# A change to a kernel

A Trainium2 kernel in raw Bass. Each change is traced through the code before it is run; then its result is given, and at the end why.

## The inputs

From the reference program:

~~~python
kernel_name = 'mk_audio_tower_d1_tok_audfeat768_r4_da238d'
~~~

The reference program's inputs, by name, type and shape:

~~~text
x: float32 [64, 256, 192]
L0_tok_W_w: float32 [192, 192]
L0_tok_W_b: float32 [192]
L0_tok_b: float32 [192]
L0_tok_V_w: float32 [1, 192]
L0_tok_V_b: float32 [1]
L0_tok_P_w: float32 [192, 192]
L0_tok_P_b: float32 [192]
L0_attn_basis_w: float32 [64, 192]
L0_attn_core: float32 [64, 64]
L0_attn_head_residual: float32 [12, 64, 64]
L0_attn_value_w: float32 [192, 192]
L0_attn_value_b: float32 [192]
L0_ffn_gate_weight: float32 [8, 192]
L0_ffn_gate_bias: float32 [8]
L0_ffn_w1: float32 [8, 128, 192]
L0_ffn_w2: float32 [8, 192, 128]
L0_ffn_w3: float32 [8, 128, 192]
L0_ffn_sw1: float32 [128, 192]
L0_ffn_sw2: float32 [192, 128]
L0_ffn_sw3: float32 [128, 192]
~~~

## The kernel

This version passes the check below. Parts that the changes do not touch are left out, as marked.

~~~python
import numpy as np
import concourse.bass as bass
from concourse import mybir
from contextlib import ExitStack
F32 = mybir.dt.float32
F16 = mybir.dt.float16
I32 = mybir.dt.int32
ALU = mybir.AluOpType
ACT = mybir.ActivationFunctionType
AX = mybir.AxisListType
B, S, D = 64, 256, 192
PL, STRIDE = 4, 2
P = (S - PL) // STRIDE + 1
NH, R = 12, 64
HD = D // NH
HV = HD + 1
U = 4
NU = NH // U
UW = U * P
NP = NH // 2
QW = NP * P
E, TOPK, G = 8, 2, 4
I = 128
NE = E + 1
CUT = D + 1 - 128
SHIFT = 2.0 ** 15
TB = 4
NG = B // TB
LAST = B + 15
KT = D // 2
LAG = 4
RING = 3
HEADS_MADE, ATTN_SPLIT, HEADS_SPLIT = 1, 2, 3
LOADS = {6: "w2", 8: "w3", 10: "w1"}
CHUNKS = {9: ("w2", 0), 10: ("w2", 1), 11: ("w2", 2), 12: ("w3", 0), 13: ("w3", 1), 14: ("w3", 2),
          15: ("w1", 0), 16: ("w1", 1), 17: ("w1", 2)}
FFN_MAX, FFN_ROW, FFN_TOP, FFN_ALL, FFN_SCALES = 18, 19, 20, 21, 22
HI_SPLITS = {23: ("w2", 0), 24: ("w2", 1), 25: ("w2", 2)}
HI_SPLITS.update({26 + m: ("w3", m) for m in range(6)})
HI_SPLITS.update({32 + m: ("w1", m) for m in range(6)})
LO_SPLITS = {24: ("w2", 0), 25: ("w2", 1), 26: ("w2", 2)}
LO_SPLITS.update({27 + m: ("w3", m) for m in range(4)})
LO_SPLITS.update({33 + m: ("w1", m) for m in range(4)})
OVERWRITES = {18: 3, 27: 7, 45: 11}
def on(n):
    return 0 <= n < B
def upto(n):
    return min(n, B - 1) + 1
def walk(step):
    for it in range(LAST):
        step(it)
def windows(x):
    return bass.AP(tensor=x.tensor, offset=0, ap=[[S * D, B], [STRIDE * D, P + 1], [1, PL * D]])
def audio_tower(nc, x, x_t, w_tok, b_tok, v_tok, vb_tok, p_tok, attn_w, attn_vb, core, head_res,
                gate_w, gate_b, w1, w3, w2, eye, out):
    with ExitStack() as ctx:
        def sb(name, shape, dt=F32):
            return ctx.enter_context(nc.sbuf_tensor(name, shape, dt))
        def bank(name, n=1):
            return ctx.enter_context(nc.psum_tensor(name, [128, n * 512], F32))
        def sem(name):
            return ctx.enter_context(nc.semaphore(name))
        w_tok_s = sb("w_tok_s", [128, 2, D])
        v_tok_s = sb("v_tok_s", [128, D])
        vb_s = sb("vb_s", [128, 1])
        p_tok_s = sb("p_tok_s", [128, 2, D])
        value_b = sb("value_b", [128, D])
        gate_bias = sb("gate_bias", [128, E])
        eye_s = sb("eye_s", [128, 128])
        eye16 = sb("eye16", [128, 128], F16)
        AW = 128 + D
        attn_hi = sb("attn_hi", [128, 3, AW], F16)
        attn_lo = sb("attn_lo", [128, 2, AW], F16)
        gate_hl = sb("gate_hl", [128, 3, 2, E], F16)
        w1_hi = sb("w1_hi", [128, 3, NE * I], F16)
        w1_lo = sb("w1_lo", [128, 2, NE * I], F16)
        w3_hi = sb("w3_hi", [128, 3, NE * I], F16)
        w3_lo = sb("w3_lo", [128, 2, NE * I], F16)
        w2_hi = sb("w2_hi", [128, NE, D], F16)
        w2_lo = sb("w2_lo", [128, NE, D], F16)
        head_hi = sb("head_hi", [128, NP, 128], F16)
        head_lo = sb("head_lo", [128, NP, 128], F16)
        stage = sb("stage", [128, 64 * 53])
        gate_raw = sb("gate_raw", [128, 3, E])
        head_raw = stage[:, 0:NH * R].rearrange("p (h s) -> p h s", h=NH)
        core_raw = stage[:, NH * 128:NH * 128 + R]
        b_tok_s = stage[:, NH * 128 + 256:NH * 128 + 256 + D]
        head_sum = stage[:, NH * 128 + 128:NH * 128 + 128 + R]
        NSC = 7
        BASIS, VALUE, GATE, HEADS, W1, W3, W2 = range(NSC)
        amax = sb("amax", [128, NSC])
        amax_all = sb("amax_all", [128, NSC])
        amax_ffn = sb("amax_ffn", [128, 9])
        amax_row = sb("amax_row", [1, 3 * 128])
        amax_top = sb("amax_top", [4, 1])
        amax_top_ffn = sb("amax_top_ffn", [1, 3])
        amax_diag = sb("amax_diag", [4, 4])
        ones_row = sb("ones_row", [4, 128])
        power = sb("power", [128, NSC])
        inverse = sb("inverse", [128, NSC])
        exp_scale = sb("exp_scale", [128, 1])
# ... lines 102 to 146 left out
        FW = 3 * NE * I
# ... lines 148 to 152 left out
        GW = TB * P
# ... lines 154 to 172 left out
        s = {n: sem(n) for n in (
            "tok_params", "attn_params", "head_params", "w1_params", "w3_params", "w2_params",
            "amax_part", "amaxT_psum", "amax_diag", "amax_psum", "ffn_amax", "ffn_rows", "ffn_top", "ffn_all", "prep", "consts", "tok_ready", "attn_ready", "heads_ready", "ffn_scaled",
            "ffn_hi", "ffn_lo",
            "xT_in0", "xT_in1", "wins_in0", "wins_in1", "shifted0", "shifted1",
# ... lines 178 to 194 left out
            def load_tokens(n):
                if on(n):
                    if n >= 2:
                        sp.wait_ge(s["tok_psum"], n - 1)
                    sp.dma_start(xT[0:KT, n % 2, :, :],
                                 x_t[n, :, :].rearrange("(t p) q -> p t q", t=2)
                                 ).then_inc(s[f"xT_in{n % 2}"], 16)
            def load_frames(n):
                if on(n):
                    if n >= 2:
                        sp.wait_ge(s["half_done"], n - 1)
                    sp.dma_start(wins[:, n % 2, :, :].rearrange("p l d -> p (l d)"),
                                 windows(x)[n, :, :]).then_inc(s[f"wins_in{n % 2}"], 16)
            def shift_scores(n):
                if on(n):
                    sp.wait_ge(s["score_done"], n + 1)
                    sp.dma_start(score[0:P, n % 2, 2:4], score[1:128, n % 2, 0:2]).then_inc(s[f"shifted{n % 2}"], 16)
            def spread_latent(n):
                if on(n):
                    sp.wait_ge(s["lat_hi"], n + 1)
                    sp.dma_start(lat_b[0:R, n % RING, :], lat_a[0:R, n % RING, :]).then_inc(s[f"lat_b{n % RING}"], 16)
            def spread_hi(n):
                if on(n):
                    sp.wait_ge(s["q_hi"], NU * (n + 1))
                    for r in (0, R):
                        for c in (0, 1):
                            sp.dma_start(q_a[r:r + R, n % RING, c * QW:(c + 1) * QW],
                                         q_pair[c * R:(c + 1) * R, n % 2, :]).then_inc(s[f"spread{n % RING}"], 16)
            def spread_lo(n):
                if on(n):
                    sp.wait_ge(s["q_lo"], NU * (n + 1))
                    for c in (0, 1):
                        sp.dma_start(q_b[0:R, n % RING, c * QW:(c + 1) * QW],
                                     q_lows[c * R:(c + 1) * R, n % 2, :]).then_inc(s[f"spread{n % RING}"], 16)
            def spread_max(n):
                if on(n):
                    sp.wait_ge(s["maxT_copied"], n + 1)
                    sp.dma_start(q_b[R:R + 2, n % RING, :].rearrange("r (h n) -> r h n", h=NH),
                                 max_hlT[:, n % 2, :]).then_inc(s[f"max_rows{n % RING}"], 16)
# ... lines 234 to 279 left out
        def _(pool):
            for m, (place, value) in enumerate((
# ... lines 282 to 284 left out
                    (ones_row[:], 1.0))):
                pool.memset(place, value).then_inc(s["consts"], 1)
                pool.wait_ge(s["consts"], m + 1)
            def weigh(n):
                if on(n):
                    pool.wait_ge(s["win_exp"], n + 1)
                    pool.wait_ge(s[f"wins_in{n % 2}"], 16 * (n // 2 + 1))
                    pool.tensor_tensor(wins[0:P, n % 2, :, :], wins[0:P, n % 2, :, :],
                                       win_e[:, n % 2, :].unsqueeze(2).to_broadcast([P, PL, D]),
                                       ALU.mult).then_inc(s["prod_done"], 1)
            def halve(n):
                if on(n):
                    pool.wait_ge(s["prod_done"], n + 1)
                    if n >= 1:
                        pool.wait_ge(s["pooled_done"], n)
                    pool.tensor_tensor(half[:], wins[0:P, n % 2, 0:2, :], wins[0:P, n % 2, 2:4, :],
                                       ALU.add).then_inc(s["half_done"], 1)
            def pool_up(n):
                if on(n):
                    pool.wait_ge(s["half_done"], n + 1)
                    if n >= 2:
                        pool.wait_ge(s["pooledT_psum"], n - 1)
                    pool.tensor_tensor(pooled[:, n % 2, 0:D], half[:, 0, :], half[:, 1, :],
                                       ALU.add).then_inc(s["pooled_done"], 1)
            def both(n):
                return 0 <= n < B + LAG
            def variance(n):
                if both(n):
                    pool.wait_ge(s["mv1"], upto(n))
                    if n >= LAG:
                        pool.wait_ge(s["mv2"], n - LAG + 1)
                    pool.tensor_tensor(vpe[:], mv[:, n % 2, :, 1], eps[0:P, :].to_broadcast([P, 2]),
                                       ALU.add).then_inc(s["vpe_done"], 1)
# ... lines 318 to 327 left out
            def first_shift(n):
                if on(n):
                    pool.wait_ge(s["rstd_done"], n + 1)
                    pool.tensor_scalar(shift[:, n % 2, 0:1], mv[:, n % 2, 0, 0:1], rstd[:, n % 2, 0:1], -1.0,
                                       ALU.mult, ALU.mult).then_inc(s["shift1"], 1)
            def second_shift(n):
                if LAG <= n < B + LAG:
                    pool.wait_ge(s["rstd_done"], n + 1)
                    pool.tensor_scalar(shift[:, n % 2, 1:2], mv[:, n % 2, 1, 0:1], rstd[:, n % 2, 1:2], -1.0,
                                       ALU.mult, ALU.mult).then_inc(s["shift2"], 1)
            def first_hi(n):
                if on(n):
                    pool.wait_ge(s["xn1"], n + 1)
                    if n >= 2:
                        pool.wait_ge(s["z1T_psum"], n - 1)
                    pool.tensor_copy(z1[:, n % 2, 0:D], xn1[:, n % 2, :]).then_inc(s["z1_hi"], 1)
            def first_lo(n):
                if on(n):
                    pool.wait_ge(s["z1_hi"], n + 1)
                    pool.tensor_tensor(z1[:, n % 2, D:2 * D], xn1[:, n % 2, :], z1[:, n % 2, 0:D],
                                       ALU.subtract).then_inc(s["z1_done"], 1)
            def second_lo(n):
                if on(n):
                    pool.wait_ge(s["xn2"], n + 1)
                    pool.wait_ge(s["z2_hi"], n + 1)
                    pool.tensor_tensor(z2[:, n % 2, D:2 * D], xn2[:, n % 2, :], z2[:, n % 2, 0:D],
                                       ALU.subtract).then_inc(s["z2_done"], 1)
# ... lines 355 to 372 left out
            def inner_los(n, half_):
                pool.wait_ge(s["inner_hi_done"], n + 1)
                if not isinstance(n, int) or n >= 2:
                    pool.wait_ge(s["y_psum"], n - 1)
                pool.tensor_tensor(inner_lo[:, half_, :], inner[:, half_, :], inner_hi[:, half_, :],
                                   ALU.subtract).then_inc(s["inner_lo_done"], 1)
# ... lines 379 to 385 left out
            def tanh(n):
                if on(n):
                    act.wait_ge(s["tok_psum"], n + 1)
                    act.activation(tok_bank[:, 0:2 * D], tok_bank[:, 0:2 * D], ACT.Tanh).then_inc(s["tanh_done"], 1)
# ... lines 390 to 397 left out
            def copy_pooledT(n):
                if on(n):
                    act.wait_ge(s["pooledT_psum"], n + 1)
                    if n >= 2:
                        act.wait_ge(s["h_psum"], n - 1)
                    act.activation(pooledT[:, n % 2, :], pool_bank[:, 0:2 * P],
                                   ACT.Copy).then_inc(s["pooledT_copied"], 1)
            def copy_h(n):
                if on(n):
                    act.wait_ge(s["h_psum"], n + 1)
                    act.wait_ge(s["win_r_done"], n + 1)
                    act.activation(res[:, n, :], pool_bank[0:P, 0:D], ACT.Copy,
                                   scale=win_r[:, n % 2, :]).then_inc(s["h_copied"], 1)
            def first_norm(n):
                if on(n):
                    act.wait_ge(s["shift1"], n + 1)
                    if n >= 2:
                        act.wait_ge(s["z1_done"], n - 1)
                    act.activation(xn1[:, n % 2, :], res[:, n, :], ACT.Identity, bias=shift[:, n % 2, 0:1],
                                   scale=rstd[:, n % 2, 0:1]).then_inc(s["xn1"], 1)
# ... lines 418 to 425 left out
            def latent_low_rows(n):
                if on(n):
                    act.wait_ge(s["lat_psum"], n + 1)
                    if n >= 2:
                        act.wait_ge(s["max_psum"], NU * (n - 1))
                    act.activation(lat_d[R:128, n % 2, P:2 * P], lat_bank[R:128, 0:P], ACT.Copy)
            def latent_high_rows(n):
                if on(n):
                    act.activation(lat_d[0:R, n % 2, 0:P], lat_bank[0:R, 0:P], ACT.Copy)
            def latent_again(n):
                if on(n):
                    if n >= RING:
                        act.wait_ge(s["s_psum"], NU * (n - RING + 1))
                    act.activation(lat_a[0:R, n % RING, :], lat_bank[0:R, 0:P], ACT.Copy).then_inc(s["lat_hi"], 1)
            def query_hi(u, n):
                if on(n):
                    act.wait_ge(s["q_psum"], NU * n + u + 1)
                    if n >= 2 and u == 0:
                        act.wait_ge(s[f"spread{(n - 2) % RING}"], 16 * 6 * ((n - 2) // RING + 1))
                    act.activation(q_pair[:, n % 2, u * 2 * P:(u + 1) * 2 * P], q_bank[:, 0:2 * P],
                                   ACT.Copy).then_inc(s["q_hi"], 1)
            def copy_maxT(n):
                if on(n):
                    act.wait_ge(s["maxT_psum"], n + 1)
                    if n >= 2:
                        act.wait_ge(s[f"max_rows{(n - 2) % RING}"], 16 * ((n - 2) // RING + 1))
                    act.activation(max_hlT[:, n % 2, :], lat16[0:2 * NH, 0:P], ACT.Copy).then_inc(s["maxT_copied"], 1)
# ... lines 453 to 461 left out
            def copy_ctxT(n):
                if on(n):
                    act.wait_ge(s["ctx_psum"], NU * (n + 1))
                    if n >= 2:
                        act.wait_ge(s["att_psum"], n - 1)
                    act.activation(ctxT[:, n % 2, :], ctx_bank[:, 0:NU * P], ACT.Copy).then_inc(s["ctxT_copied"], 1)
            def second_norm(n):
                if on(n):
                    act.wait_ge(s["shift2"], n + 1)
                    if n >= 2:
                        act.wait_ge(s["z2_done"], n - 1)
                    act.activation(xn2[:, n % 2, :], res[:, n, :], ACT.Identity, bias=shift[:, (n + LAG) % 2, 1:2],
                                   scale=rstd[:, (n + LAG) % 2, 1:2]).then_inc(s["xn2"], 1)
            def second_hi(n):
                if on(n):
                    act.wait_ge(s["shift2"], n + 1)
                    if n >= 2:
                        act.wait_ge(s["z2T_psum"], n - 1)
                    act.activation(z2[:, n % 2, 0:D], res[:, n, :], ACT.Identity, bias=shift[:, (n + LAG) % 2, 1:2],
                                   scale=rstd[:, (n + LAG) % 2, 1:2]).then_inc(s["z2_hi"], 1)
# ... lines 482 to 502 left out
                window_exp(it - 2)
                exps(2, it - 9)
                query_hi(1, it - 7)
                copy_z2T(it - 13)
                copy_ctxT(it - 9)
                copy_pooledT(it - 4)
                copy_z1T(it - 6)
                if it in HI_SPLITS:
                    name, m = HI_SPLITS[it]
                    act.wait_ge(s["ffn_scaled"], 1)
                    if name == "w2":
                        act.activation(w2_hi[:, 3 * m:3 * m + 3, :], w2_raw[:, 3 * m:3 * m + 3, :], ACT.Copy,
                                       scale=inverse[:, W2:W2 + 1]).then_inc(s["ffn_hi"], 1)
                    else:
                        (c, raw, hi, lo), tile = ffn[name], m // 2
                        cols = slice(m % 2 * FW // 6, (m % 2 + 1) * FW // 6)
                        act.activation(hi[:, tile, cols], raw[:, tile, cols], ACT.Copy,
                                       scale=inverse[:, c:c + 1]).then_inc(s["ffn_hi"], 1)
            walk(step)
            act.wait_ge(s["logits_copied"], B)
            act.activation(logits[:], logits[:], ACT.Tanh, scale=gate_scale[0:P, :]).then_inc(s["gate_tanh"], 1)
            def silus(n, half_):
                act.wait_ge(s["h1_psum"], n + 1)
                if not isinstance(n, int) or n >= 2:
                    act.wait_ge(s["inner_done"], n - 1)
                act.activation(silu[:, half_, :], banks[half_][:, 0:TB * P], ACT.Silu,
                               scale=power[:, W1:W1 + 1]).then_inc(s["silu_done"], 1)
            def inner_his(n, half_):
                act.wait_ge(s["inner_done"], n + 1)
                if not isinstance(n, int) or n >= 2:
                    act.wait_ge(s["y_psum"], n - 1)
                act.activation(inner_hi[:, half_, :], inner[:, half_, :], ACT.Copy).then_inc(s["inner_hi_done"], 1)
            for m in range(2):
                silus(m, m)
                inner_his(m, m)
            with act.Fori(1, NE * NG // 2) as q:
                for m in range(2):
                    silus(2 * q + m, m)
                    inner_his(2 * q + m, m)
        @block.vector
        def _(dve):
            prepared = [0]
            def link(ins):
                prepared[0] += 1
                ins.then_inc(s["prep"], 1)
                dve.wait_ge(s["prep"], prepared[0])
            def scale_of(c0, c1):
                link(dve.tensor_scalar(amax_all[:, c0:c1], amax_all[:, c0:c1], 2.0 ** -100, None, ALU.max))
                link(dve.tensor_scalar(power[:, c0:c1].bitcast(I32), amax_all[:, c0:c1].bitcast(I32),
                                       0x7F800000, None, ALU.bitwise_and))
                link(dve.reciprocal(inverse[:, c0:c1], power[:, c0:c1]))
            def split(hi, lo, raw, lo_raw, hi_part, c):
                link(dve.tensor_scalar(hi, raw, inverse[:, c:c + 1], None, ALU.mult))
                link(dve.scalar_tensor_tensor(lo, lo_raw, inverse[:, c:c + 1], hi_part, ALU.mult, ALU.subtract))
            link(dve.memset(ctx_bank[:, :], 0.0))
            dve.wait_ge(s["tok_params"], 16 * 5)
            link(dve.tensor_copy(eye16[:], eye_s[:]))
            dve.tensor_tensor(w_tok_s[96:128, 1, :], w_tok_s[96:128, 1, :], b_tok_s[96:128, :],
                              ALU.add).then_inc(s["tok_ready"], 1)
            def biggest(c, src, axis):
                return dve.tensor_reduce(amax[:, c:c + 1], src, axis, ALU.max, apply_absolute_value=True)
            def make_heads():
                dve.wait_ge(s["head_params"], 16 * 2)
                link(dve.tensor_reduce(head_sum, head_raw.rearrange("p h s -> p s h"), AX.X, ALU.add))
                link(dve.tensor_tensor(core_raw, core_raw, head_sum, ALU.subtract))
                link(dve.tensor_scalar(core_raw, core_raw, 1.0 / NH, None, ALU.mult))
                link(dve.tensor_tensor(head_raw, head_raw, core_raw.unsqueeze(1).to_broadcast([128, NH, R]),
                                       ALU.add))
                dve.wait_ge(s["attn_params"], 16 * 5)
                link(biggest(BASIS, attn_raw[:, 0:2, 0:128], AX.XY))
                link(biggest(VALUE, attn_raw[:, 0:2, 128:AW], AX.XY))
                link(biggest(GATE, gate_raw[:, 0:2, :], AX.XY))
                biggest(HEADS, head_raw, AX.XY).then_inc(s["amax_part"], 1)
            def spread_amax():
                dve.wait_ge(s["amaxT_psum"], 1)
                link(dve.tensor_reduce(amax_top[:], s_bank[0:4, 0:128], AX.X, ALU.max))
                link(dve.tensor_scalar(amax_top[:], amax_top[:], 2.0 ** -100, None, ALU.max))
                link(dve.tensor_scalar(amax_top[:].bitcast(I32), amax_top[:].bitcast(I32), 0x7F800000, None,
                                       ALU.bitwise_and))
                dve.tensor_tensor(amax_diag[:], eye_s[0:4, 0:4], amax_top[:].to_broadcast([4, 4]),
                                  ALU.mult).then_inc(s["amax_diag"], 1)
            def split_attn():
                dve.wait_ge(s["amax_psum"], 1)
                link(dve.tensor_copy(power[:, 0:4], s_bank[:, 128:132]))
                link(dve.reciprocal(inverse[:, 0:4], power[:, 0:4]))
                split(attn_hi[:, :, 0:128], attn_lo[:, :, 0:128], attn_raw[:, :, 0:128],
                      attn_raw[:, 0:2, 0:128], attn_hi[:, 0:2, 0:128], BASIS)
                split(attn_hi[:, :, 128:AW], attn_lo[:, :, 128:AW], attn_raw[:, :, 128:AW],
                      attn_raw[:, 0:2, 128:AW], attn_hi[:, 0:2, 128:AW], VALUE)
                link(dve.memset(gate_hl[:, 2, 1, :], 0.0))
                split(gate_hl[:, :, 0, :], gate_hl[:, 0:2, 1, :], gate_raw[:], gate_raw[:, 0:2, :],
                      gate_hl[:, 0:2, 0, :], GATE)
                dve.tensor_scalar(gate_scale[:], power[:, GATE:GATE + 1], 0.5, None,
                                  ALU.mult).then_inc(s["attn_ready"], 1)
            def split_heads():
                pair_raw = head_raw.rearrange("p (q a) s -> p q (a s)", a=2)
                split(head_hi[:], head_lo[:], pair_raw, pair_raw, head_hi[:], HEADS)
                link(dve.tensor_tensor(exp_scale[:], power[:, BASIS:BASIS + 1], power[:, BASIS:BASIS + 1], ALU.mult))
                link(dve.tensor_tensor(exp_scale[:], exp_scale[:], power[:, HEADS:HEADS + 1], ALU.mult))
                dve.tensor_scalar(exp_scale[:], exp_scale[:], R ** -0.5, None, ALU.mult).then_inc(s["heads_ready"], 1)
            def measure(name, m):
                dve.wait_ge(s[f"{name}_params"], 16)
                if name == "w2":
                    src, c = w2_raw[:, 3 * m:3 * m + 3, :], W2
                else:
                    src, c = ffn[name][1][:, 0:2, m * FW // 9:(m + 1) * FW // 9], ffn[name][0]
                col = 3 * (c - W1) + m
                dve.tensor_reduce(amax_ffn[:, col:col + 1], src, AX.XY, ALU.max,
                                  apply_absolute_value=True).then_inc(s["ffn_amax"], 1)
            def join_amax():
                dve.wait_ge(s["ffn_amax"], 9)
                dve.tensor_reduce(amax[:, W1:NSC], amax_ffn[:].rearrange("p (k c) -> p k c", c=3), AX.X,
                                  ALU.max).then_inc(s["ffn_amax"], 1)
            def top_amax():
                dve.wait_ge(s["ffn_rows"], 16)
                dve.tensor_reduce(amax_top_ffn[:], amax_row[:].rearrange("o (p c) -> o c p", c=3), AX.X,
                                  ALU.max).then_inc(s["ffn_top"], 1)
            def scale_ffn():
                dve.wait_ge(s["ffn_all"], 16)
                scale_of(W1, NSC)
                link(dve.tensor_scalar(inner_scale[:], inverse[:, W1:W1 + 1], 0.25, None, ALU.mult))
                link(dve.tensor_tensor(down_scale[:], power[:, W1:W1 + 1], power[:, W3:W3 + 1], ALU.mult))
                link(dve.tensor_tensor(down_scale[:], down_scale[:], power[:, W2:W2 + 1], ALU.mult))
                dve.tensor_scalar(down_scale[:], down_scale[:], 4.0, None, ALU.mult).then_inc(s["ffn_scaled"], 1)
            def split_lo(name, m):
                dve.wait_ge(s["ffn_hi"], sorted(HI_SPLITS).index([i for i in HI_SPLITS if HI_SPLITS[i] == (name, m)][0]) + 1)
                if name == "w2":
                    part = slice(3 * m, 3 * m + 3)
                    dve.scalar_tensor_tensor(w2_lo[:, part, :], w2_raw[:, part, :], inverse[:, W2:W2 + 1], w2_hi[:, part, :],
                                             ALU.mult, ALU.subtract).then_inc(s["ffn_lo"], 1)
                else:
                    (c, raw, hi, lo), tile = ffn[name], m // 2
                    cols = slice(m % 2 * FW // 6, (m % 2 + 1) * FW // 6)
                    dve.scalar_tensor_tensor(lo[:, tile, cols], raw[:, tile, cols], inverse[:, c:c + 1],
                                             hi[:, tile, cols], ALU.mult, ALU.subtract).then_inc(s["ffn_lo"], 1)
            def score_token(c, n):
                if on(n):
# ... lines 640 to 648 left out
            def window_max(n):
                if on(n):
                    dve.wait_ge(s[f"shifted{n % 2}"], 16 * (n // 2 + 1))
                    dve.tensor_reduce(win_top[:, n % 2, :], score[0:P, n % 2, :], AX.X, ALU.max,
                                      negate=True).then_inc(s["win_max_done"], 1)
# ... lines 654 to 660 left out
            def window_recip(n):
                if on(n):
                    dve.wait_ge(s["win_z_done"], n + 1)
                    if n >= 2:
                        dve.wait_ge(s["h_copied"], n - 1)
                    dve.reciprocal(win_r[:, n % 2, :], pooled[:, n % 2, D:D + 1]).then_inc(s["win_r_done"], 1)
            def first_stats(n):
                if on(n):
                    dve.wait_ge(s["h_copied"], n + 1)
                    if n >= 1:
                        dve.wait_ge(s["mv1"], n)
                    dve.bn_stats(stats[:, 0, :], res[:, n, :]).then_inc(s["stats1"], 1)
            def first_mean(n):
                if on(n):
                    dve.wait_ge(s["stats1"], n + 1)
                    if n >= 2:
                        dve.wait_ge(s["shift1"], n - 1)
                    dve.bn_aggr(mv[:, n % 2, 0, :], stats[:, 0, :]).then_inc(s["mv1"], 1)
            def latent_lo(n):
                if on(n):
                    dve.wait_ge(s["lat_hi"], n + 1)
                    dve.tensor_tensor(lat_a[R:128, n % RING, :], lat_bank[R:128, 0:P], lat_d[R:128, n % 2, P:2 * P],
                                      ALU.subtract).then_inc(s["lat_lo"], 1)
# ... lines 684 to 692 left out
            def query_lo(u, n):
                if on(n):
                    dve.wait_ge(s["q_hi"], NU * n + u + 1)
                    cols = slice(u * 2 * P, (u + 1) * 2 * P)
                    dve.tensor_tensor(q_lows[:, n % 2, cols], q_bank[:, 0:2 * P], q_pair[:, n % 2, cols],
                                      ALU.subtract).then_inc(s["q_lo"], 1)
            def maxima(u, n):
                if on(n):
                    dve.wait_ge(s["max_psum"], NU * n + u + 1)
                    dve.tensor_reduce(row_max[:, n % 2, :].rearrange("p (a q) -> p q a", a=2)[:, 2 * u:2 * u + 2, :],
                                      max_bank[0:P, 0:UW].rearrange("p (q a m) -> p q a m", q=2, a=2),
                                      AX.X, ALU.max).then_inc(s["max_done"], 1)
            def max_hi(n):
                if on(n):
                    dve.wait_ge(s["max_done"], NU * (n + 1))
                    if n >= 2:
                        dve.wait_ge(s["maxT_psum"], n - 1)
                    dve.tensor_scalar(max_hl[:, n % 2, 0:NH], row_max[:, n % 2, :], -1.0 / SHIFT, None,
                                      ALU.mult).then_inc(s["max_hi"], 1)
            def max_lo(n):
                if on(n):
                    dve.wait_ge(s["max_hi"], n + 1)
                    dve.scalar_tensor_tensor(max_hl[:, n % 2, NH:2 * NH], row_max[:, n % 2, :], -1.0 / SHIFT,
                                             max_hl[:, n % 2, 0:NH], ALU.mult, ALU.subtract
                                             ).then_inc(s["max_hl_done"], 1)
            def attention_recip(n):
                if on(n):
                    dve.wait_ge(s["att_psum"], n + 1)
                    dve.reciprocal(recip[:], att_ps[:, :, HD]).then_inc(s["recip_done"], 1)
            def attention_scale(n):
                if on(n):
                    dve.wait_ge(s["recip_done"], n + 1)
                    dve.tensor_tensor(att_ps[:, :, 0:HD], att_ps[:, :, 0:HD],
                                      recip[:].unsqueeze(2).to_broadcast([P, NH, HD]),
                                      ALU.mult).then_inc(s["att_done"], 1)
            def residual(n):
                if on(n):
                    dve.wait_ge(s["att_done"], n + 1)
                    row = res[:, n, :].rearrange("p (h d) -> p h d", d=HD)
                    dve.tensor_tensor(row, att_ps[:, :, 0:HD], row, ALU.add).then_inc(s["res_done"], 1)
            def second_stats(n):
                if on(n):
                    dve.wait_ge(s["res_done"], n + 1)
                    if n >= 1:
                        dve.wait_ge(s["mv2"], n)
                    dve.bn_stats(stats[:, 1, :], res[:, n, :]).then_inc(s["stats2"], 1)
            def second_mean(n):
                if on(n):
                    dve.wait_ge(s["stats2"], n + 1)
                    if n + LAG >= LAG + 2:
                        dve.wait_ge(s["shift2"], n - 1)
                    dve.bn_aggr(mv[:, (n + LAG) % 2, 1, :], stats[:, 1, :]).then_inc(s["mv2"], 1)
            def gate_logits(n):
                if on(n):
                    dve.wait_ge(s["logit_psum"], n + 1)
                    dve.tensor_reduce(logits[:, n, :], turn_bank[0:P, 0:2 * E].rearrange("p (c e) -> p e c", c=2),
                                      AX.X, ALU.add).then_inc(s["logits_copied"], 1)
            def step(it):
                attention_recip(it - 10)
                attention_scale(it - 10)
                first_mean(it - 6)
                residual(it - 10)
                window_max(it - 2)
                second_stats(it - 10)
                query_lo(2, it - 8)
                second_mean(it - 10)
                maxima(2, it - 8)
                latent_lo(it - 7)
                max_hi(it - 8)
                max_lo(it - 8)
                score_token(0, it - 1)
                value_copy(it - 8)
                gate_logits(it - 15)
                query_lo(0, it - 7)
                window_recip(it - 4)
                score_token(1, it - 1)
                maxima(0, it - 7)
                query_lo(1, it - 7)
                window_sum(it - 3)
                first_stats(it - 5)
                maxima(1, it - 7)
                if it == HEADS_MADE:
                    make_heads()
                    spread_amax()
                if it == ATTN_SPLIT:
                    split_attn()
                if it == HEADS_SPLIT:
                    split_heads()
                if it in CHUNKS:
                    measure(*CHUNKS[it])
                if it == FFN_MAX:
                    join_amax()
                if it == FFN_TOP:
                    top_amax()
                if it == FFN_SCALES:
                    scale_ffn()
                if it in LO_SPLITS:
                    split_lo(*LO_SPLITS[it])
            walk(step)
            def inners(n, half_):
                dve.wait_ge(s["silu_done"], n + 1)
                dve.wait_ge(s["h3_psum"], n + 1)
                dve.scalar_tensor_tensor(inner[:, half_, :], banks[2 + half_][:, 0:GW], inner_scale[:],
                                         silu[:, half_, :], ALU.mult, ALU.mult).then_inc(s["inner_done"], 1)
            def accumulate(n, g, e, half_):
                dve.wait_ge(s["y_psum"], n + 1)
                if not isinstance(n, int) or n >= 1:
                    dve.wait_ge(s["acc_done"], n)
                for b in range(TB):
                    y = banks[4 + 2 * half_ + b // 2][0:P, (b % 2) * 256:(b % 2) * 256 + D]
                    r = res[:, TB * g + b, :]
                    weight = down_scale[0:P, :] if e == E else choice[:, TB * g + b, e:e + 1]
                    ins = dve.scalar_tensor_tensor(r, y, weight, r, ALU.mult, ALU.add)
                ins.then_inc(s["acc_done"], 1)
            steps = [0]
            def then(ins):
                steps[0] += 1
                ins.then_inc(s["gate_step"], 1)
                dve.wait_ge(s["gate_step"], steps[0])
            def compare(out_, val, tmp, n, d):
                then(dve.tensor_tensor(tmp[:, :, 0:n - d], val[:, :, 0:n - d], val[:, :, d:n], ALU.is_ge))
                then(dve.tensor_tensor(out_[:, :, d:n], out_[:, :, d:n], tmp[:, :, 0:n - d], ALU.add))
                then(dve.tensor_tensor(out_[:, :, 0:n - d], out_[:, :, 0:n - d], tmp[:, :, 0:n - d], ALU.subtract))
            def of_group(values):
                return (values.rearrange("p b g -> p (b g)").unsqueeze(2).to_broadcast([P, B * G, E // G]))
            def gate_part(m):
                pair = biased.rearrange("p b (g e) -> p b g e", e=E // G)
                in_pairs = masked.rearrange("p b (g e) -> p (b g) e", e=E // G)
                if m == 0:
                    dve.wait_ge(s["gate_tanh"], 1)
                    then(dve.tensor_scalar(sig, logits[:], 0.5, 0.5, ALU.mult, ALU.add))
                    then(dve.tensor_tensor(biased, sig, gate_bias[0:P, :].unsqueeze(1).to_broadcast([P, B, E]),
                                           ALU.add))
                elif m == 1:
                    then(dve.tensor_tensor(group, pair[:, :, :, 0], pair[:, :, :, 1], ALU.add))
                    dve.wait_ge(s["ranks_started"], G + E)
                    compare(group_rank, group, group_cmp, G, 1)
                elif m == 2:
                    compare(group_rank, group, group_cmp, G, 2)
                elif m == 3:
                    compare(group_rank, group, group_cmp, G, 3)
                elif m == 4:
                    then(dve.tensor_scalar(group_cmp, group_rank, 1.5, None, ALU.is_lt))
                    then(dve.tensor_scalar(group, group_cmp, 1e30, -1e30, ALU.mult, ALU.add))
                elif m == 5:
                    then(dve.tensor_tensor(in_pairs, biased.rearrange("p b (g e) -> p (b g) e", e=E // G),
                                           of_group(group_cmp), ALU.mult))
                    then(dve.tensor_tensor(in_pairs, in_pairs, of_group(group), ALU.add))
                elif m < 5 + E:
                    compare(rank, masked, comp, E, m - 5)
                elif m == 5 + E:
                    then(dve.scalar_tensor_tensor(masked, rank, TOPK - 0.5, sig, ALU.is_lt, ALU.mult))
                    then(dve.tensor_reduce(norm[:, :, 0], masked, AX.X, ALU.add))
                elif m == 6 + E:
                    then(dve.tensor_scalar(norm, norm, 1e-6, None, ALU.add))
                    then(dve.reciprocal(norm, norm))
                    then(dve.tensor_scalar(norm, norm, down_scale[0:P, :], None, ALU.mult))
                else:
                    then(dve.tensor_tensor(choice[:], masked, norm.to_broadcast([P, B, E]), ALU.mult))
            inners(0, 0)
            for n in range(NG):
                inners(n + 1, (n + 1) % 2)
                accumulate(n, n, E, n % 2)
                gate_part(n)
            def experts(g, last=False):
                for e in range(E):
                    n = NG + E * g + e
                    if not (last and e == E - 1):
                        inners(n + 1, 1 - e % 2)
                    accumulate(n, g, e, e % 2)
            with dve.Fori(0, NG - 1) as g:
                experts(g)
            experts(NG - 1, last=True)
        @block.tensor
        def _(pe):
            def mm(out_, lhsT, rhs, start=True, stop=True):
                return pe.matmul(out_, lhsT, rhs, start=start, stop=stop)
            def split_product(out_, left, right):
                terms = [(0, 0), (1, 0), (2, 0), (0, 1), (1, 1)]
                for m, (tile, lo) in enumerate(terms):
                    last = mm(out_, left(tile, lo), right(tile, lo), start=(m == 0), stop=(m == len(terms) - 1))
                return last
            def norm_transposes(dst16, z, par):
                for c in range(3):
                    last = pe.transpose(dst16[:, c * 128:c * 128 + P], z[:, par, c * 128:(c + 1) * 128],
                                        eye16[0:P, 0:P])
                return last
            def token_layer(c, n):
                if on(n):
                    if c == 0:
                        if n == 0:
                            pe.wait_ge(s["consts"], 11)
                            pe.wait_ge(s["tok_ready"], 1)
                        pe.wait_ge(s[f"xT_in{n % 2}"], 16 * (n // 2 + 1))
                        if n >= 1:
                            pe.wait_ge(s["score_done"], n)
                    for tile, k in enumerate((KT, KT + 1)):
                        last = mm(tok_bank[:, c * D:(c + 1) * D], xT[0:k, n % 2, tile, c * 128:(c + 1) * 128],
                                  w_tok_s[0:k, tile, :], start=(tile == 0), stop=(tile == 1))
                    if c == 1:
                        last.then_inc(s["tok_psum"], 1)
            def bank_free(*readers):
                for done, n in readers:
                    if on(n):
                        pe.wait_ge(done, n + 1)
                        return
            def spread_amax():
                pe.wait_ge(s["amax_part"], 1)
                pe.transpose(s_bank[0:4, 0:128], amax[:, 0:4], eye_s[:]).then_inc(s["amaxT_psum"], 1)
                pe.wait_ge(s["amax_diag"], 1)
                mm(s_bank[:, 128:132], ones_row[:], amax_diag[:]).then_inc(s["amax_psum"], 1)
            def pooled_transposes(n, *readers):
                if on(n):
                    bank_free(*readers)
                    pe.wait_ge(s["pooled_done"], n + 1)
                    pe.wait_ge(s["win_z_done"], n + 1)
                    for tile, at in enumerate((0, CUT)):
                        last = pe.transpose(pool_bank[:, tile * P:(tile + 1) * P], pooled[:, n % 2, at:at + 128],
                                            eye_s[0:P, 0:P])
                    last.then_inc(s["pooledT_psum"], 1)
            def pooled_layer(n, *readers):
                if on(n):
                    bank_free(*readers)
                    if n == 0:
                        pe.wait_ge(s["attn_params"], 16 * 5)
                    pe.wait_ge(s["pooledT_copied"], n + 1)
                    for tile in range(2):
                        last = mm(pool_bank[0:P, 0:D], pooledT[:, n % 2, tile * P:(tile + 1) * P], p_tok_s[:, tile, :],
                                  start=(tile == 0), stop=(tile == 1))
                    last.then_inc(s["h_psum"], 1)
            def first_transposes(n, *readers):
                if on(n):
                    bank_free(*readers)
                    pe.wait_ge(s["z1_done"], n + 1)
                    norm_transposes(lat16, z1, n % 2).then_inc(s["z1T_psum"], 1)
            def latent_layer(n, *readers):
                if on(n):
                    if n == 0:
                        pe.wait_ge(s["attn_ready"], 1)
                    bank_free(*readers)
                    pe.wait_ge(s["z1T_copied"], n + 1)
                    split_product(lat_bank[:, 0:P], lambda tile, lo: (attn_lo if lo else attn_hi)[:, tile, 0:128],
                                  lambda tile, lo: z1T[:, n % 2, tile, :]).then_inc(s["lat_psum"], 1)
            def max_transpose(n, *readers):
                if on(n):
                    bank_free(*readers)
                    pe.wait_ge(s["max_hl_done"], n + 1)
                    pe.transpose(lat16[0:2 * NH, 0:P], max_hl[:, n % 2, :], eye16[0:P, 0:P]).then_inc(s["maxT_psum"], 1)
            def queries(u, n):
                if on(n):
                    if u == 0 and n == 0:
                        pe.wait_ge(s["heads_ready"], 1)
                    if u == 0:
                        pe.wait_ge(s["lat_lo"], n + 1)
                    if n >= 1 or u:
                        pe.wait_ge(s["q_lo"], NU * n + u)
                    for k in range(2):
                        o = q_bank[:, k * P:(k + 1) * P]
                        mm(o, head_hi[:, 2 * u + k, :], lat_a[:, n % RING, :], stop=False)
                        last = mm(o, head_lo[:, 2 * u + k, :], lat_a[:, n % RING, :], start=False)
                    last.then_inc(s["q_psum"], 1)
            def max_scores(u, n, vals_before=-1):
                if on(n):
                    pe.wait_ge(s["q_hi"], NU * n + u + 1)
                    bank_free((s["val_done"], vals_before))
                    if n >= 1 or u:
                        pe.wait_ge(s["max_done"], NU * n + u)
                    for k in range(2):
                        c = (2 * u + k) * P
                        last = mm(max_bank[0:P, k * 2 * P:(k + 1) * 2 * P], q_pair[:, n % 2, c:c + P],
                                  lat_d[:, n % 2, :])
                    last.then_inc(s["max_psum"], 1)
            def value_layer(n, u, before):
                if on(n):
                    if n == 0:
                        pe.wait_ge(s["attn_ready"], 1)
                    if before >= 0:
                        pe.wait_ge(s["max_done"], NU * B if before >= B else NU * before + u + 1)
                    pe.wait_ge(s["z1T_copied"], n + 1)
                    split_product(max_bank[0:P, 0:D], lambda tile, lo: z1T[:, n % 2, tile, :],
                                  lambda tile, lo: (attn_lo if lo else attn_hi)[:, tile, 128:AW]
                                  ).then_inc(s["val_psum"], 1)
            def scores(u, n):
                if on(n):
                    if u == 0:
                        turn = n // RING + 1
                        pe.wait_ge(s[f"max_rows{n % RING}"], 16 * turn)
                        pe.wait_ge(s[f"lat_b{n % RING}"], 16 * turn)
                        pe.wait_ge(s[f"spread{n % RING}"], 16 * 6 * turn)
                    if n >= 1 or u:
                        pe.wait_ge(s["exp_done"], NU * n + u)
                    cols = slice(u * UW, (u + 1) * UW)
                    mm(s_bank[0:P, 0:UW], lat_a[:, n % RING, :], q_a[:, n % RING, cols], stop=False)
                    mm(s_bank[0:P, 0:UW], lat_b[:, n % RING, :], q_b[:, n % RING, cols],
                       start=False).then_inc(s["s_psum"], 1)
            def weighted(u, n):
                if on(n):
                    pe.wait_ge(s["exp_done"], NU * n + u + 1)
                    if u == 0:
                        pe.wait_ge(s["val_done"], n + 1)
                        if n >= 1:
                            pe.wait_ge(s["ctxT_copied"], n)
                    for h in range(U):
                        last = pe.matmul(ctx_bank[32 * h:32 * h + HV, u * P:(u + 1) * P],
                                         vals[:, n % 2, u * U + h, :], probs[:, (n + u) % 2, h * P:(h + 1) * P],
                                         start=True, stop=True, tile_position=(0, 32 * h))
                    last.then_inc(s["ctx_psum"], 1)
            def attention_transposes(n, *readers):
                if on(n):
                    bank_free(*readers)
                    pe.wait_ge(s["ctxT_copied"], n + 1)
                    for u in range(NU):
                        last = pe.transpose(turn_bank[0:P, u * 128:(u + 1) * 128], ctxT[:, n % 2, u * P:(u + 1) * P],
                                            eye_s[:])
                    last.then_inc(s["att_psum"], 1)
            def second_transposes(n, *readers):
                if on(n):
                    bank_free(*readers)
                    pe.wait_ge(s["z2_done"], n + 1)
                    norm_transposes(turn16, z2, n % 2).then_inc(s["z2T_psum"], 1)
            def gate_layer(n, *readers):
                if on(n):
                    bank_free(*readers)
                    pe.wait_ge(s["z2T_copied"], n + 1)
                    for tile in range(3):
                        last = mm(turn_bank[0:P, 0:2 * E], z2T[:, n, tile, :],
                                  gate_hl[:, tile, :, :].rearrange("p c e -> p (c e)"),
                                  start=(tile == 0), stop=(tile == 2))
                    last.then_inc(s["logit_psum"], 1)
            def step(it):
                latent_layer(it - 7, (s["z1T_copied"], it - 7), (s["maxT_copied"], it - 9), (s["lat_lo"], it - 8))
                token_layer(1, it - 1)
                max_scores(2, it - 8)
                pooled_layer(it - 5, (s["pooledT_copied"], it - 5), (s["h_copied"], it - 6))
                scores(1, it - 9)
                gate_layer(it - 15, (s["res_done"], it - 10), (s["z2T_copied"], it - 14), (s["logits_copied"], it - 16))
                value_layer(it - 8, 2, it - 8)
                queries(0, it - 7)
                max_transpose(it - 8, (s["lat_lo"], it - 7), (s["z1T_copied"], it - 7), (s["maxT_copied"], it - 9))
                weighted(0, it - 9)
                scores(2, it - 9)
                max_scores(0, it - 7, vals_before=it - 8)
                second_transposes(it - 13, (s["logits_copied"], it - 15), (s["res_done"], it - 10), (s["z2T_copied"], it - 14))
                queries(1, it - 7)
                weighted(1, it - 9)
                pooled_transposes(it - 4, (s["h_copied"], it - 5), (s["pooledT_copied"], it - 5))
                weighted(2, it - 9)
                token_layer(0, it)
                max_scores(1, it - 7)
                first_transposes(it - 6, (s["maxT_copied"], it - 8), (s["lat_lo"], it - 7), (s["z1T_copied"], it - 7))
                queries(2, it - 7)
                attention_transposes(it - 9, (s["z2T_copied"], it - 13), (s["logits_copied"], it - 15), (s["res_done"], it - 10))
                scores(0, it - 8)
                if it == HEADS_MADE:
                    spread_amax()
            walk(step)
            for name, count in (("score_done", B), ("h_copied", B), ("val_done", B), ("logits_copied", B),
                                ("q_lo", NU * B), ("max_done", NU * B), ("exp_done", NU * B), ("ctxT_copied", B),
                                ("maxT_copied", B), ("lat_lo", B), ("res_done", B), ("z2T_copied", B),
                                ("ffn_hi", 15), ("ffn_lo", 11)):
                pe.wait_ge(s[name], count)
            def up(n, g, e, half_):
                z = z2T[:, bass.ts(g, TB), :, :]
                cols = slice(e * I, (e + 1) * I)
                for first, hi, lo, read, done in ((0, w1_hi, w1_lo, "silu_done", "h1_psum"),
                                                  (2, w3_hi, w3_lo, "inner_done", "h3_psum")):
                    if not isinstance(n, int) or n >= 2:
                        pe.wait_ge(s[read], n - 1)
                    split_product(banks[first + half_][:, 0:TB * P],
                                  lambda tile, low: (lo if low else hi)[:, tile, cols],
                                  lambda tile, low: z[:, :, tile, :]).then_inc(s[done], 1)
            def down(n, e, half_):
                pe.wait_ge(s["inner_lo_done"], n + 1)
                if not isinstance(n, int) or n >= 2:
                    pe.wait_ge(s["acc_done"], n - 1)
                for b in range(TB):
                    y = banks[4 + 2 * half_ + b // 2][0:P, (b % 2) * 256:(b % 2) * 256 + D]
                    cols = slice(b * P, (b + 1) * P)
                    mm(y, inner_hi[:, half_, cols], w2_hi[:, e, :], stop=False)
                    mm(y, inner_hi[:, half_, cols], w2_lo[:, e, :], start=False, stop=False)
                    last = mm(y, inner_lo[:, half_, cols], w2_hi[:, e, :], start=False)
                last.then_inc(s["y_psum"], 1)
            def shared_pair(q, last=False):
                up(2 * q + 1, 2 * q + 1, E, 1)
                down(2 * q, E, 0)
                up(2 * q + 2, 0 if last else 2 * q + 2, 0 if last else E, 0)
                down(2 * q + 1, E, 1)
            def experts(g, last=False):
                for e in range(E):
                    n = NG + E * g + e
                    if e < E - 1:
                        up(n + 1, g, e + 1, 1 - e % 2)
                    elif not last:
                        up(n + 1, g + 1, 0, 0)
                    down(n, e, e % 2)
            up(0, 0, E, 0)
            shared_pair(0)
            with pe.Fori(1, NG // 2 - 1) as q:
                shared_pair(q)
            shared_pair(NG // 2 - 1, last=True)
            with pe.Fori(0, NG - 1) as g:
                experts(g)
            experts(NG - 1, last=True)
def kernel(**inputs):
    import concourse.bacc as bacc
    from concourse.bass_utils import run_bass_kernel_spmd
    v = {n: np.asarray(a) for n, a in inputs.items()}
    f32 = np.float32
    def two_tiles(w, bias):
        t = np.zeros((128, 2, D), f32)
        t[:, 0] = w.T[0:128]
        t[128 - CUT:127, 1] = w.T[128:D]
        t[127, 1] = bias
        return t
    def three_tiles(w):
        t = w.T
        return np.stack([t[0:128], np.concatenate([t[128:D], t[0:R]]), t[R:D]], 1)
    def halves(w, bias):
        t = np.zeros((128, 2, D), f32)
        t[0:KT] = w.T.reshape(2, KT, D).transpose(1, 0, 2)
        t[KT, 1] = bias
        return t
# ... lines 1115 to 1121 left out
    laid = {
# ... lines 1123 to 1131 left out
        "core": np.tile(v["L0_attn_core"], (2, 1)),
        "head_res": np.tile(heads, (2, 1, 1)),
# ... lines 1134 to 1142 left out
    for name, a in laid.items():
        a = np.ascontiguousarray(a)
        arrays[f"in_{name}"] = a
        args.append(nc.dram_tensor(f"in_{name}", a.shape, mybir.dt.from_np(a.dtype), kind="ExternalInput").ap())
    args.append(nc.dram_tensor("out", (B, P, D), F32, kind="ExternalOutput").ap())
# ... lines 1148 to 1151 left out
~~~

## The check

Each version is built for the chip and then run in the instruction-level simulator with its race detector on. The run must end, and the outputs must be finite and agree with the reference within bounds. A version can fail by a data race, a semaphore race, a deadlock, NaN or inf, wrong values, a read of memory that it has not written, or a refusal by the build. The simulator fills memory that was never written with NaN and refuses most reads of bytes that still belong to an earlier tile.

## Change 1, to the kernel above

~~~diff
--- before.py
+++ after.py
@@ -30,7 +30,7 @@
 KT = D // 2
 LAG = 4
 RING = 3
-HEADS_MADE, ATTN_SPLIT, HEADS_SPLIT = 1, 2, 3
+HEADS_MADE, AMAX_SPREAD, ATTN_SPLIT, HEADS_SPLIT = 1, 2, 3, 4
 LOADS = {6: "w2", 8: "w3", 10: "w1"}
 CHUNKS = {9: ("w2", 0), 10: ("w2", 1), 11: ("w2", 2), 12: ("w3", 0), 13: ("w3", 1), 14: ("w3", 2),
           15: ("w1", 0), 16: ("w1", 1), 17: ("w1", 2)}
@@ -568,6 +568,7 @@
                 link(dve.tensor_scalar(core_raw, core_raw, 1.0 / NH, None, ALU.mult))
                 link(dve.tensor_tensor(head_raw, head_raw, core_raw.unsqueeze(1).to_broadcast([128, NH, R]),
                                        ALU.add))
+            def measure_attn():
                 dve.wait_ge(s["attn_params"], 16 * 5)
                 link(biggest(BASIS, attn_raw[:, 0:2, 0:128], AX.XY))
                 link(biggest(VALUE, attn_raw[:, 0:2, 128:AW], AX.XY))
@@ -773,6 +774,8 @@
                 maxima(1, it - 7)
                 if it == HEADS_MADE:
                     make_heads()
+                if it == AMAX_SPREAD:
+                    measure_attn()
                     spread_amax()
                 if it == ATTN_SPLIT:
                     split_attn()
@@ -881,7 +884,7 @@
                 if on(n):
                     if c == 0:
                         if n == 0:
-                            pe.wait_ge(s["consts"], 11)
+                            pe.wait_ge(s["consts"], 1)
                             pe.wait_ge(s["tok_ready"], 1)
                         pe.wait_ge(s[f"xT_in{n % 2}"], 16 * (n // 2 + 1))
                         if n >= 1:
@@ -897,6 +900,7 @@
                         pe.wait_ge(done, n + 1)
                         return
             def spread_amax():
+                pe.wait_ge(s["consts"], 11)
                 pe.wait_ge(s["amax_part"], 1)
                 pe.transpose(s_bank[0:4, 0:128], amax[:, 0:4], eye_s[:]).then_inc(s["amaxT_psum"], 1)
                 pe.wait_ge(s["amax_diag"], 1)
@@ -1043,7 +1047,7 @@
                 queries(2, it - 7)
                 attention_transposes(it - 9, (s["z2T_copied"], it - 13), (s["logits_copied"], it - 15), (s["res_done"], it - 10))
                 scores(0, it - 8)
-                if it == HEADS_MADE:
+                if it == AMAX_SPREAD:
                     spread_amax()
             walk(step)
             for name, count in (("score_done", B), ("h_copied", B), ("val_done", B), ("logits_copied", B),
~~~

### Trace

1. The diff, hunk by hunk.
   - Constants: `AMAX_SPREAD` = 2 is new; `ATTN_SPLIT` goes 2 to 3 and `HEADS_SPLIT` 3 to 4.
   - `make_heads` is cut before `dve.wait_ge(s["attn_params"], 16 * 5)`; the rest becomes `measure_attn` (`amax`, `amax_part`).
   - Vector `step`: `measure_attn` and `spread_amax` run at it=2.
   - Tensor `token_layer`: the `consts` wait falls from 11 to 1.
   - Tensor `spread_amax`: gains `consts` >= 11.
   - Tensor `step`: `spread_amax` moves from it=1 to it=2 (`s_bank`).

2. Names. `measure_attn` uses `biggest`, `attn_raw`, `head_raw` and `gate_raw`, all in the same enclosing scope. `make_heads` now ends with `link(...)` on `head_raw`, which waits on `prep`, so `biggest(HEADS, head_raw, ...)` at it=2 reads landed data. The first three maxima are linked, and the last increments `amax_part`; the tensor queue waits for it before the transpose of `amax[:, 0:4]`.

3. Can the two engines wait on each other at it=2? On the tensor queue, it=2 holds `token_layer(1, 1)`, `token_layer(0, 2)` (`score_done` >= 2), then `spread_amax`. The vector queue runs both `score_token(., 1)` calls in it=2 before its `spread_amax`. Assuming `score_done` counts one per completed token, as those waits use it, token 0 is done in vector it=1. Then `token_layer(1, 1)` gives `tok_psum`=2, `tanh(1)` runs, `score_token` gives 2, `token_layer(0, 2)` goes, and the tensor queue arrives at `amax_part`. Next come `amaxT_psum`, `amax_diag` and `amax_psum`; `split_attn` at it=3 waits for the last. `window_max(0)` at it=2 needs the shift DMA, which needs only `score_done` >= 1. No cycle.

4. Do later consumers still get their data? `latent_layer(0)` is at it=7 behind `attn_ready`, now raised at vector it=3. `queries(0, 0)` is at it=7 behind `heads_ready`, raised at it=4. The vector engine needs nothing from those products before then. Both waits are semaphores, so a later raise delays and does not reorder.

5. `s_bank`: transposed into columns 0:128, then the product into 128:132. The vector reduce of columns 0:128 is linked before `amax_diag`, so the tensor write into the same bank follows the read. `split_attn` reads 128:132 after `amax_psum`. `scores(0, 0)` is at tensor it=8, behind `attn_ready` through `latent_layer(0)`. The bank is free of overlap.

6. Do raw buffers live longer now? `head_raw` sits in `stage`, and is read until vector it=4. `LOADS` begin at it=6; their waits, and the places of `attn_raw` and the raw weights, are left out. The visible early writer `copy_h(0)` needs `pooled_layer(0)` at tensor it=5, behind `token_layer(0, 4)` and `score_done` >= 4. That count comes from vector it=4, after the linked `split_attn` of it=3. `split_heads` at it=4 comes after that score, but its reads are of `stage`, not of `res` by any printed line.

7. What does `consts` >= 1 cover? `token_layer` reads `xT[0:k, ...]` with k = 96 and 97, and `w_tok_s`. Rows 0:96 come by DMA (`xT_in0` >= 16). Partition 96 of tile 1 is the row meeting the bias, and no DMA writes it; it must come from the memsets. `w_tok_s` is behind `tok_ready`. The memset entries before `ones_row` are left out, so whether the `xT` row is entry 0 cannot be read here. The Pool loop waits `s["consts"], m + 1` after each, so count 1 means exactly that entry 0 has completed; the GPSIMD page of the Trainium skill says completion for writes means data landed in SBUF. The threshold itself is no semaphore race.

8. Other users of the constants. `ones_row` is read in `spread_amax`, behind the new `consts` >= 11. Later tensor users (`lat_d`, `vals`, `lat_b`) come after it=2 on that queue. Scalar writes to `lat_d` follow `lat_psum` of it=7, hence after all eleven. Pool's `eps` use follows its own waits. Before tensor it=2, the visible dependents are `tanh`, the scores and the frames; none visibly touches a memset constant besides `xT`.

9. Weighing: the moved chain has no cycle, no bank overlap and no lost ordering. The riskiest access is the read of `xT` partition 96 at `consts` >= 1; were its memset later in the hidden list, a race would be met first. Printed lines show no such conflict, and `pe.wait_ge(s["consts"], 11)` in `spread_amax` closes the remaining readers. The forecast is a pass.

Verdict before the run: it passes the check (chance of passing: 77 in 100).

### Result

The version passed the check. It also gave the right result on a Trainium2 chip.

## Why change 1 passed

A near version failed with a data race:

~~~text
RaceCondition: Single-core race (core 0)
READ(ones_row) without proper synchronization with prior op WRITE(ones_row) which is Pool instruction #15, but this READ is only synchronized with Pool instructions through #5.
Prior Instruction I-1269 :  PL Memset wait:S[consts]>=10 out=[dt.float32@ones_row_set:[[128, 4], [1, 128]]] mode=Const constant=1065353216  update:S[consts]++1
Current Instruction I-10959 :  PE Matmult wait:S[amax_diag]>=1 out=[dt.float32@s_bank_set+128:[[512, 128], [1, 4]]] in=[dt.float32@amax_diag_set:[[4, 4], [1, 4]], dt.float32@ones_row_set:[[128, 4], [1, 128]]] start_tensor_calc=True stop_tensor_calc=True tile_size=(32, 128) tile_position=(0, 0)  update:S[amax_psum]++1
~~~

From that version to this one:

~~~diff
--- before.py
+++ after.py
@@ -901,4 +901,5 @@
                         return
             def spread_amax():
+                pe.wait_ge(s["consts"], 11)
                 pe.wait_ge(s["amax_part"], 1)
                 pe.transpose(s_bank[0:4, 0:128], amax[:, 0:4], eye_s[:]).then_inc(s["amaxT_psum"], 1)
@@ -932,5 +933,4 @@
                 if on(n):
                     if n == 0:
-                        pe.wait_ge(s["consts"], 11)
                         pe.wait_ge(s["attn_ready"], 1)
                     bank_free(*readers)
~~~

The easiest break was the first tensor read of `ones_row`. Change 1 lowers the tensor queue's first `consts` wait from 11 to 1, and `ones_row` is the last memset in Pool's list. Its reader is `mm(s_bank[:, 128:132], ones_row[:], amax_diag[:])` in `spread_amax`. What keeps it right is `pe.wait_ge(s["consts"], 11)`, now the first line of `spread_amax`: the count reaches 11 only when the `ones_row` memset, which itself waits for `consts` >= 10, has completed.

The near version had that wait in another function, under `if n == 0:` before `attn_ready`; the `bank_free(*readers)` after it marks `latent_layer`, which the tensor queue reaches for n = 0 at it=7. `spread_amax` runs at it=2. The message names the pair: Pool instruction #15, Memset I-1269, `wait:S[consts]>=10`, against Matmult I-10959, which waits only on `amax_diag` and is ordered with Pool only through #5. The chain behind `amax_diag` carries no later Pool memset.

The deciding rule, from the code and the message: a reader on another engine needs a wait that covers its producer's completion. The one remaining earlier reader, `token_layer` at `consts` >= 1, depends on the left-out memset order; the pass shows no conflict there.

The trace in hindsight. Step 8 decided it: `ones_row` is read behind the new wait, and later tensor users follow on that queue. Step 6 has a false phrase: "after the linked `split_attn` of it=3". Its last instruction is not linked; it increments `attn_ready` with no wait on `prep`. The preceding operations are linked, so the conclusion stands. Step 7 left the place of the `xT` memset open; the pass settles that entry 0 sufficed for the checker and the chip run gave right values. Step 6 rested on left-out placements, and step 3 on an assumed meaning of `score_done`, whose increment is not printed.

To carry over. When a wait that covers several constants is lowered or moved, list every reader on that queue between the old place and the new one, and find for each the wait that covers its own memset.
